# A change to a kernel

A Trainium2 kernel in raw Bass. Each change is traced through the code before it is run; then its result is given, and at the end why.

## The inputs

From the reference program:

~~~python
kernel_name = 'mk_sandwich_d2_jaxref_r8_8a5b8b'
~~~

The reference program's inputs, by name, type and shape:

~~~text
L0_attn_x: float32 [2, 512, 512]
L0_attn_Win: float32 [64, 512]
L0_attn_bin: float32 [64]
L0_attn_ln1_w: float32 [4, 64]
L0_attn_ln1_b: float32 [4, 64]
L0_attn_phz_re: float32 [4, 64]
L0_attn_phz_im: float32 [4, 64]
L0_attn_lc_re: float32 [4, 64]
L0_attn_lc_im: float32 [4, 64]
L0_attn_sc_lin: float32 [4, 64]
L0_attn_ln2_w: float32 [4, 64]
L0_attn_ln2_b: float32 [4, 64]
L0_attn_W1: float32 [4, 256, 64]
L0_attn_b1: float32 [4, 256]
L0_attn_W2: float32 [4, 64, 256]
L0_attn_b2: float32 [4, 64]
L0_attn_lnl_w: float32 [64]
L0_attn_lnl_b: float32 [64]
L0_attn_Wout: float32 [512, 64]
L0_attn_bout: float32 [512]
L0_ffn_packed_weight: int32 [512, 256]
L0_ffn_block_scales: float32 [512, 32]
L0_ffn_global_scale: float32 [1]
L0_ffn_lora_A: float32 [16, 512]
L0_ffn_lora_B: float32 [512, 16]
L1_attn_in_proj_w: float32 [512, 2048]
L1_attn_conv_w: float32 [1024, 4]
L1_attn_conv_b: float32 [1024]
L1_attn_x_proj_w: float32 [64, 1024]
L1_attn_dt_proj_w: float32 [1024, 32]
L1_attn_dt_bias: float32 [1024]
L1_attn_A_log: float32 [1024, 16]
L1_attn_D_param: float32 [1024]
L1_attn_out_proj_w: float32 [512, 1024]
L1_attn_dt_ln_w: float32 [32]
L1_attn_B_ln_w: float32 [16]
L1_attn_C_ln_w: float32 [16]
L1_ffn_w1: float32 [1792, 512]
L1_ffn_w1_scale: float32 [14, 4]
L1_ffn_w3: float32 [1792, 512]
L1_ffn_w3_scale: float32 [14, 4]
L1_ffn_w2: float32 [512, 1792]
L1_ffn_w2_scale: float32 [4, 14]
~~~

## The kernel

This version passes the check below. Parts that the changes do not touch are left out, as marked.

~~~python
from contextlib import ExitStack
import concourse.bass as bass
from concourse import mybir
F32 = mybir.dt.float32
I32 = mybir.dt.int32
ALU = mybir.AluOpType
ACT = mybir.ActivationFunctionType
AX_X = mybir.AxisListType.X
P = 128
W = 512
TOK = 1024
SEQ = 512
CH = 256
NCHUNK = TOK // CH
TB = CH // P
KT = W // P
DEPTH, DIM, DFF = 4, 64, 256
DIN, NS, RK = 1024, 16, 32
# ... lines 19 to 24 left out
DRING = 4
BRING = 3
FINE, COARSE = 32, 16
# ... lines 28 to 75 left out
    31: ["P.g11"],
}
def pieces(k, u):
    for name in AT[u]:
        who, what = name.split(".")
# ... lines 81 to 86 stand in the diff
    name = what.rstrip("0123456789")
    return name, int(what[len(name):] or 0)
SEGS = [(0, RK), (RK, RK + NS), (RK + NS, RK + 2 * NS)]
ROUNDS = range(-1, NCHUNK + 2)
def build(nc, a, out):
    ctx = ExitStack()
    with ctx:
        def sb(name, shape, dt=F32):
            return ctx.enter_context(nc.sbuf_tensor(name, shape, dt))
        def sem(name):
            return ctx.enter_context(nc.semaphore(name))
        PS = ctx.enter_context(nc.psum_tensor("PS", [P, 8, 512], F32))
        TR = (0, 1)
        MMB = (2, 3)
        GUB = (4, 5)
        YAB = (6, 7)
# ... lines 103 to 107 left out
        XR = sb("XR", [P, TOK // P, W])
        HT = sb("HT", [P, 2, KT, CH])
        XF = sb("XF", [P, KT, CH])
        LR = sb("LR", [P, TB, W])
        LP = sb("LP", [P, TB, W])
        weff = sb("weff", [P, 4, W])
        diagD = sb("diagD", [P, CT, P])
        ring = sb("ring", [P, SLOTS, 2048])
        DT = sb("DT", [P, 2, CT, CH])
        DTX = sb("DTX", [P, 2, CT, CH])
        XI = sb("XI", [P, CT, CH + 4])
        XC = sb("XC", [P, CT, CH])
        TH = sb("TH", [P, 2, CH])
        Y = sb("Y", [P, 2, TB, DIN])
        BB = sb("BB", [P, 2, 2, CH])
        DA = sb("DA", [P, DRING, HCT, CH])
        DBX = sb("DBX", [P, BRING, HCT, CH])
        H = sb("H", [P, 2, HCT, CH])
        HC = sb("HC", [P, UNITS, HCT])
        G = sb("G", [P, 2, W])
        GT = sb("GT", [P, 2, CH])
        HJ = sb("HJ", [P, 2, CH])
        SP = sb("SP", [P, TB, 64])
        SPN = sb("SPN", [P, 2, TB, 64])
        DR = sb("DR", [48, CH])
        HN = sb("HN", [P, SEQ])
        BS = sb("BS", [P, 8, TB, 6])
        MV = sb("MV", [P, 8, TB, 2])
        VE = sb("VE", [P, 8, TB])
        RS = sb("RS", [P, 8, TB])
# ... lines 138 to 140 left out
        NA = sb("NA", [P, P])
        scb = sb("scb", [P, 12 * NJ])
        cv = sb("cv", [P, CT, 3])
        XN0 = DTX[:, :, :, :].rearrange("p a c t -> p (a c t)").rearrange("p (n w) -> p n w", w=W)
        XT0 = DT[:, :, :, :].rearrange("p b (k e) t -> p b k (e t)", k=KT)
        COS = Y[:, 0, :, :].rearrange("p a (b t) -> p (a b) t", t=SEQ)
        SIN = Y[:, 1, :, :].rearrange("p a (b t) -> p (a b) t", t=SEQ)
        wk = DA[:, :, :, :].rearrange("p a c t -> p (a c t)").rearrange("p (n t) -> p n t", t=SEQ)
        wk2 = DBX[:, :, :, :].rearrange("p a c t -> p (a c t)").rearrange("p (n t) -> p n t", t=SEQ)
        hid = XC[:, :, :].rearrange("p c t -> p (c t)").rearrange("p (n t) -> p n t", t=SEQ)
        hth = H[:, :, :, :].rearrange("p a c t -> p (a c t)").rearrange("p (n t) -> p n t", t=SEQ)
        Hs, SQ, RSTD, Z, S, MR, MI = (wk[:, i, :] for i in range(7))
        T0 = wk[:, 7, :]
        UR, VI, HB = (wk2[:, i, :] for i in range(3))
        xi4 = XI[:, :, :].rearrange("p c t -> p (c t)")
        codes = LR[:, :, :].rearrange("p a t -> p (a t)").bitcast(I32).rearrange("p (h o) -> p h o", h=2)
        fieldf = LP[:, :, :].rearrange("p a t -> p (a t)").rearrange("p (h o) -> p h o", h=2)
        packed = XF[:, :, :].rearrange("p k t -> p (k t)").bitcast(I32).rearrange("p (h o) -> p h o", h=2)
        bsc = HT[:, 1, :, :].rearrange("p k t -> p (k t)").rearrange("p (h o) -> p h o", h=2)
        dtmp = wk2[:, 3:5, :]
        gsb = sb("gsb", [P, 1])
        FR = sb("FR", [P, DEPTH, FINE + 1])
        FI = sb("FI", [P, DEPTH, FINE + 1])
        CR = sb("CR", [P, DEPTH, COARSE + 1])
# ... lines 165 to 171 stand in the diff
        ident, cen_m, avg_m = C("ident"), C("cen"), C("avg")
        w1_at = BB[:, :, :, :].rearrange("p a b t -> p (a b t)")
        w2_at = G[:, 0, :]
        win_at = G[:, 1, 0:KT * DIM]
        winT = win_at.rearrange("p (k d) -> p k d", k=KT)
        w1T = w1_at.rearrange("p (l f) -> p l f", l=DEPTH)
        w2T = w2_at.rearrange("p (l f d) -> p l f d", l=DEPTH, f=2)
        woutT = wp[:, WP["wout"][0]:WP["wout"][1]]
        xpT = wp[:, WP["xp"][0]:WP["xp"][1]].rearrange("p (c e) -> p c e", c=CT)
        la_at = GT[0:16, :, :].rearrange("r a t -> r (a t)")
        loraA = la_at.rearrange("r (k i) -> r k i", k=4)
        loraB = HJ[0:16, :, :].rearrange("r a t -> r (a t)")
        dpT = lw[0:RK, :]
# ... lines 185 to 195 stand in the diff
            ffn0_prod ffn0_copied r3_stats r3_rstd x2n turned_x2 ht r2_stats r2_rstd r4_stats r4_rstd
            in_prod in_copied carry tail_kept conv conv_tanh xc
            xp_prod sp ms ms_rstd spn turned_bc dr b_stored
            dt_prod dt_split dt_log dt_ready dtx
            skip_prod skip_copied
            bb0 bb1 dbx decay states state_kept turned_h y_sum
# ... lines 202 to 206 left out
        readers = [("xt0_copied", i + 1) for i in range(8)]
# ... lines 208 to 239 left out
        def bank(name, value):
            return PS[:, MMB[mm_index[(name, value)] % 2], :]
        stream, last_use = [], {}
        for k in ROUNDS:
            for n in range(UNITS):
                for what, c in pieces(k, n):
# ... lines 246 to 249 left out
                    for it in uses:
                        if it not in last_use:
                            stream.append(it)
                        last_use[it] = (k, n)
        item = {it: q for q, it in enumerate(stream)}
# ... lines 255 to 257 left out
        def freed(kind, c, i):
            q = item[(kind, c, i)]
            return s[f"free{q % SLOTS}"], q // SLOTS + 1
        def in_done(c, m):
            return freed("ip", c, m // 2) if m % 2 else (s["in_prod"], 2 * c + m // 2 + 1)
        def z_done(c, i):
# ... lines 264 to 277 stand in the diff
            for g in range(2):
                sp.dma_start(bsc[:, g, :], a["bs"][16 * g:16 * g + 16, None, :].to_broadcast((16, 8, W))
                             ).then_inc(s["deq_in"], 16)
            sp.dma_start(gsb[:, :], a["gs"][None, :].to_broadcast((P, 1))).then_inc(s["deq_in"], 16)
            for dst, n in ((lw[:, :], "lw"), (la_at, "la"), (loraB, "lb")):
                sp.dma_start(dst, a[n]).then_inc(s["deq_in"], 16)
            sp.dma_start(scb[:, :], a["sc"][None, :].to_broadcast((P, 12 * NJ))).then_inc(s["misc_in"], 16)
            sp.dma_start(boutb[:, :], a["bout"][None, :].to_broadcast((P, W))).then_inc(s["misc_in"], 16)
            sp.dma_start(rmsb[:, :], a["rms"][None, :].to_broadcast((P, 64))).then_inc(s["misc_in"], 16)
            for j in range(NJ + 1):
                if j < NJ:
                    if j >= SLOTS:
                        sp.wait_ge(s[f"st{j % SLOTS}"], 16 * (j // SLOTS))
                    sp.dma_start(ring[:, j % SLOTS, 0:1536], a["wq"][j]).then_inc(s[f"pw{j % SLOTS}"], 16)
                if j >= 1:
                    sp.wait_ge(s["scaled"], j)
                    sp.dma_start(wsc[j - 1], ring[:, (j - 1) % SLOTS, 0:1536]).then_inc(s[f"st{(j - 1) % SLOTS}"], 16)
            for i in range(SLOTS):
                sp.wait_ge(s[f"st{i}"], 16 * len(range(i, NJ, SLOTS)))
            def fetch(q):
                kind, c, i = stream[q]
                if q >= SLOTS:
                    sp.wait_ge(*freed(*stream[q - SLOTS]))
# ... lines 301 to 304 left out
                sp.dma_start(dst, src).then_inc(s[f"ld{q % SLOTS}"], 16)
            def spread_b(c, m):
                g = 8 * c + m
                if m == 0:
                    sp.wait_ge(s["b_stored"], 16 * (c + 1))
                if g >= 2:
                    sp.wait_ge(s["dbx"], 4 * (g - 1))
# ... lines 312 to 317 left out
            for k in ROUNDS:
                for u in range(UNITS):
                    if 0 <= k < NCHUNK and u % 4 == 0 and u // 4 + 2 < NS // 2:
                        spread_b(k, u // 4 + 2)
                    for what, c in pieces(k, u):
                        if what == "turn_bc":
                            sp.wait_ge(s["dr"], c + 1)
                            sp.dma_start(b_rows[c], DR[RK:RK + NS, :]).then_inc(s["b_stored"], 16)
# ... lines 326 to 336 left out
                    for what, c in pieces(k, u):
                        if what == "result":
                            sp.wait_ge(s["result"], TB * (c + 1))
                            sp.dma_start(out.rearrange("(n p) v -> p n v", p=P)[:, TB * c:TB * c + TB, :],
                                         XR[:, TB * c:TB * c + TB, :]).then_inc(s["stored_out"], 16)
# ... lines 342 to 344 left out
            sp.wait_ge(s["stored_out"], 16 * NCHUNK)
        @block.tensor
        def _(pe):
            def turn(dst, src, srcs=4):
                for i in range(srcs):
                    last = pe.transpose(dst[:, i * P:(i + 1) * P], src(i), ident)
                return last
            def free(name, value):
                i = mm_index[(name, value)]
# ... lines 354 to 399 stand in the diff
                    if g >= 1:
                        pe.wait_ge(s["y_sum"], 2 * (g - 1) + tb + 1)
                    turn(PS[:, TR[tb], :], lambda i: H[:, g % 2, i, tb * P:(tb + 1) * P]
                         ).then_inc(s["turned_h"], 1)
            for k in ROUNDS:
                for u in range(UNITS):
                    if 0 <= k < NCHUNK:
                        scan_turn(UNITS * k + u)
                    for what, c in pieces(k, u):
# ... lines 409 to 414 stand in the diff
                                pe.matmul(bank("a_read", TB * c + tb + 1), HN[64 * b:64 * b + 64, t0:t0 + P],
                                          woutT[64 * b:64 * b + 64, :], start=True, stop=True
                                          ).then_inc(s["attn_out"], 1)
                        elif what == "turn_xn":
                            for tb in range(TB):
                                pe.wait_ge(s["xn"], TB * c + tb + 1)
                                free("xt", TB * c + tb + 1)
                                turn(bank("xt", TB * c + tb + 1),
                                     lambda e: LR[:, tb, 256 * (e // 2) + e % 2:256 * (e // 2) + 256:2]
                                     ).then_inc(s["turned_xn"], 1)
                        elif name == "ffn":
                            pe.wait_ge(s["weff_ready"], 4)
                            pe.wait_ge(s["xt"], TB * c + i + 1)
                            free("ffn0_copied", TB * c + i + 1)
                            for e in range(4):
                                last = pe.matmul(bank("ffn0_copied", TB * c + i + 1),
                                                 HT[:, c % 2, e, i * P:(i + 1) * P], weff[:, e, :],
                                                 start=e == 0, stop=e == 3)
                            last.then_inc(s["ffn0_prod"], 1)
# ... lines 434 to 439 left out
                        elif name == "in":
# ... lines 441 to 447 left out
                            for e in range(2):
                                o = ((2 * i + e) % HCT) * P
                                for kk in range(KT):
                                    last = pe.matmul(dst[:, e * CH:(e + 1) * CH], wi[:, kk, o:o + P],
                                                     HT[:, c % 2, kk, :], start=kk == 0, stop=kk == KT - 1)
                            last.then_inc(in_done(c, i)[0], 1)
                        elif what == "x_proj":
# ... lines 455 to 457 left out
                            for tb in range(TB):
                                for e in range(CT):
                                    last = pe.matmul(dst[:, 64 * tb:64 * tb + 64], XC[:, e, tb * P:(tb + 1) * P],
                                                     xpT[:, e, :], start=e == 0, stop=e == CT - 1)
                            last.then_inc(s["xp_prod"], 1)
                        elif what == "turn_bc":
# ... lines 464 to 466 left out
                            for tb in range(TB):
                                last = pe.transpose(dst[0:48, tb * P:(tb + 1) * P], SPN[:, c % 2, tb, 0:48], ident)
                            last.then_inc(s["turned_bc"], 1)
                        elif what in ("dt0", "dt1"):
                            pe.wait_ge(s["dr"], c + 1)
                            for m in (2 * i, 2 * i + 1):
                                free("dt_split", 4 * c + m + 1)
                                dst = bank("dt_split", 4 * c + m + 1)
                                for e in range(2):
                                    o = (2 * m + e) * P
                                    last = pe.matmul(dst[:, e * CH:(e + 1) * CH], dpT[:, o:o + P], DR[0:RK, :],
                                                     start=True, stop=True)
                                last.then_inc(s["dt_prod"], 1)
                        elif name == "skip":
                            pe.wait_ge(s["diag_ready"], 1)
                            for h in range(2):
                                r = 4 * c + 2 * i + h + 1
                                free("skip_copied", r)
                                for e in range(HCT):
                                    last = pe.matmul(bank("skip_copied", r)[:, e * P:(e + 1) * P],
# ... lines 487 to 489 left out
                        elif name == "z":
# ... lines 491 to 495 left out
                            for kk in range(KT):
                                last = pe.matmul(bank("z_read", 4 * c + i + 1), HT[:, c % 2, kk, tb * P:(tb + 1) * P],
# ... lines 498 to 506 left out
                        elif name == "out":
# ... lines 508 to 514 left out
                            for e in range(HCT):
                                last = pe.matmul(bank("out_copied", TB * c + tb + 1),
# ... lines 517 to 520 left out
                            elif h == 1:
                                last.then_inc(s["out_prod"], 1)
# ... lines 523 to 528 left out
                        elif name == "g":
# ... lines 530 to 535 left out
                            for e in range(2):
                                for kk in range(KT):
                                    last = pe.matmul(PS[:, GUB[g % 2], e * CH:(e + 1) * CH],
                                                     ring[:, slot, (e * KT + kk) * P:(e * KT + kk + 1) * P],
                                                     XF[:, kk, :], start=kk == 0, stop=kk == KT - 1)
                            last.then_inc(s["gu_prod"], 1)
                        elif name == "w":
# ... lines 543 to 547 left out
                            for tb in range(TB):
                                last = pe.matmul(PS[:, YAB[tb], :], HJ[:, g % 2, tb * P:(tb + 1) * P],
                                                 ring[:, slot, 1024:1536], start=i == 0, stop=i == NJ - 1)
                            last.then_inc(freed("w", c, i)[0], 1)
        @block.scalar
        def _(act):
            step = [0]
            def link(ins):
# ... lines 556 to 561 stand in the diff
            act.wait_ge(s["unit"], 1)
            link(act.activation(pz[:, 1, :], pz[:, 0, :], ACT.Ln))
# ... lines 564 to 590 stand in the diff
                if u == 0:
                    act.wait_ge(s["dt_ready"], k + 1)
                    if k == 0:
                        act.wait_ge(s["na_exp"], 1)
                if g >= DRING:
                    act.wait_ge(s["states"], g - DRING + 1)
                for i in range(HCT):
                    ct = HCT * h + i
                    last = act.activation(DA[:, g % DRING, i, :], DT[:, k % 2, ct, :], ACT.Exp,
                                          scale=NA[:, ct * NS + n:ct * NS + n + 1])
                last.then_inc(s["decay"], 1)
            for k in ROUNDS:
                for u in range(UNITS):
# ... lines 604 to 609 left out
                    for what, c in pieces(k, u):
                        name, i = parts(what)
                        if what == "turn_xn":
                            for tb in range(TB):
# ... lines 614 to 616 left out
                                if c == 1 and tb == 0:
                                    act.wait_ge(s["weff_ready"], 4)
                                act.activation(HT[:, c % 2, :, tb * P:(tb + 1) * P],
                                               bank("xt", TB * c + tb + 1).rearrange("p (k t) -> p k t", k=KT),
                                               ACT.Copy).then_inc(s["xt"], 1)
# ... lines 622 to 654 left out
                        elif what in ("dt0", "dt1"):
# ... lines 656 to 659 left out
                            for m in (2 * i, 2 * i + 1):
                                act.wait_ge(s["dt_prod"], 4 * c + m + 1)
                                src = bank("dt_split", 4 * c + m + 1)
                                for e in range(2):
# ... lines 664 to 666 left out
                                    last = act.activation(DT[:, c % 2, ct, :], src[:, e * CH:(e + 1) * CH],
# ... lines 668 to 700 left out
                        elif name == "out" and i % 2:
# ... lines 702 to 705 left out
                            if c == 0 and tb == 0:
                                act.wait_ge(s["weff_ready"], 4)
                            act.activation(LP[:, tb, :], bank("out_copied", TB * c + tb + 1), ACT.Copy
                                           ).then_inc(s["out_copied"], 1)
                        elif what == "turn_x3":
                            for tb in range(TB):
# ... lines 712 to 714 left out
                                act.activation(XF[:, :, tb * P:(tb + 1) * P],
                                               bank("xf", TB * c + tb + 1).rearrange("p (k t) -> p k t", k=KT),
                                               ACT.Copy).then_inc(s["xf"], 1)
# ... lines 718 to 724 left out
                        elif what == "y_done":
                            act.wait_ge(*freed("w", c, NJ - 1))
                            act.wait_ge(s["turned_x3"], TB * (c + 1))
                            for tb in range(TB):
                                act.activation(LP[:, tb, :], PS[:, YAB[tb], :], ACT.Copy).then_inc(s["y_copied"], 1)
        @block.gpsimd
        def _(pool):
            step = [0]
            def link(ins):
                step[0] += 1
                ins.then_inc(s["pool_step"], 1)
                pool.wait_ge(s["pool_step"], step[0])
            link(pool.memset(half[:, :], -0.5))
            pool.memset(cv[:, :, :], 0.0)
            link(pool.memset(HC[:, :, :], 0.0))
            pool.wait_ge(s["cst_in"], 16)
# ... lines 741 to 748 stand in the diff
            pool.wait_ge(s["misc_in"], 48)
            for j in range(NJ):
                pool.wait_ge(s[f"pw{j % SLOTS}"], 16 * (j // SLOTS + 1))
                w = ring[:, j % SLOTS, 0:1536].rearrange("p (q m) -> p q m", q=12)
                pool.tensor_tensor(w, w, scb[:, 12 * j:12 * j + 12][:, :, None].to_broadcast((P, 12, P)), ALU.mult
# ... lines 754 to 767 left out
            def keep(g):
                pool.wait_ge(s["states"], g + 1)
                pool.tensor_copy(HC[:, g % UNITS, :], H[:, g % 2, :, CH - 1]).then_inc(s["state_kept"], 1)
# ... lines 771 to 795 left out
        def _(dve):
            step = [0]
            def mark(ins):
                step[0] += 1
                ins.then_inc(s["dve_step"], 1)
            def settle():
                dve.wait_ge(s["dve_step"], step[0])
            def link(ins):
                mark(ins)
                settle()
            def tt(o, x, y, op):
                return dve.tensor_tensor(o, x, y, op)
            def ts(o, x, s1, s2, op0, op1=None):
                return dve.tensor_scalar(o, x, s1, s2, op0) if op1 is None else dve.tensor_scalar(o, x, s1, s2, op0, op1)
            def stt(o, x, sc, y, op0, op1):
                return dve.scalar_tensor_tensor(o, x, sc, y, op0, op1)
            def stats(src, i, eps, done):
                for tb in range(TB):
                    mark(dve.bn_stats(BS[:, i, tb, :], src(tb)))
                settle()
                for tb in range(TB):
                    mark(dve.bn_aggr(MV[:, i, tb, :], BS[:, i, tb, :]))
                settle()
                ts(VE[:, i, :], MV[:, i, :, 1], eps, None, ALU.add).then_inc(s[done], 1)
            def normalise(dst, src, i, tb):
                return ts(dst, src, MV[:, i, tb, 0:1], RS[:, i, tb:tb + 1], ALU.subtract, ALU.mult)
            dve.wait_ge(s["cst_in"], 16)
            re, im = C("phz_re"), C("phz_im")
            mark(tt(pz[:, 2, :], re, re, ALU.mult))
            mark(tt(pz[:, 3, :], im, im, ALU.mult))
            settle()
            link(tt(pz[:, 4, :], pz[:, 2, :], pz[:, 3, :], ALU.add))
# ... lines 828 to 834 stand in the diff
                link(tt(pz[:, 9, :], pz[:, 9, :], pz[:, 0, :], ALU.mult))
                link(ts(pz[:, 9, :], pz[:, 9, :], -0.5, 1.5, ALU.mult, ALU.add))
                link(tt(pz[:, 1, :], pz[:, 1, :], pz[:, 9, :], ALU.mult))
            tt(pz[:, 7, :], pz[:, 4, :], pz[:, 1, :], ALU.mult).then_inc(s["unit"], 1)
            link(tt(pz[:, 10, :], pz[:, 1, :], pz[:, 5, :], ALU.mult))
            for F in (FR, CR):
                mark(dve.memset(F[:, :, 0:1], 1.0))
            for F in (FI, CI):
                mark(dve.memset(F[:, :, 0:1], 0.0))
            mark(tt(FR[:, :, 1], re, pz[:, 10, :], ALU.mult))
            mark(tt(FI[:, :, 1], im, pz[:, 10, :], ALU.mult))
            settle()
# ... lines 847 to 853 left out
            def cmul(outs, x, y, shape):
                (xr, xi), (yr, yi) = x, y
                n = 1
                for d in shape:
                    n *= d
                tmp = [t[:, 0:n] for t in tt4]
                if len(shape) == 2:
                    tmp = [t.rearrange("p (a b) -> p a b", a=shape[0]) for t in tmp]
                mark(tt(tmp[0], xr, yr, ALU.mult))
                mark(tt(tmp[1], xi, yi, ALU.mult))
                mark(tt(tmp[2], xr, yi, ALU.mult))
                mark(tt(tmp[3], xi, yr, ALU.mult))
                settle()
                mark(tt(outs[0], tmp[0], tmp[1], ALU.subtract))
                mark(tt(outs[1], tmp[2], tmp[3], ALU.add))
                settle()
            def powers(R, I, top):
                m = 1
                while m < top:
                    bc = (P, DEPTH, m)
                    cmul((R[:, :, m + 1:2 * m + 1], I[:, :, m + 1:2 * m + 1]),
# ... lines 875 to 969 stand in the diff
                dve.wait_ge(s["dbx"], g + 1)
                if g >= 2:
                    dve.wait_ge(s["turned_h"], 2 * (g - 1))
                    dve.wait_ge(s["state_kept"], g - 1)
                for i in range(HCT):
                    first = HC[:, u, i:i + 1] if k % 2 else 0.0
                    last = dve.tensor_tensor_scan(H[:, g % 2, i, :], DA[:, g % DRING, i, :], DBX[:, g % BRING, i, :],
                                                  first, ALU.mult, ALU.add)
                last.then_inc(s["states"], 1)
            def add_y(g):
# ... lines 980 to 983 left out
                for tb in range(TB):
# ... lines 985 to 989 left out
                    stt(y, PS[:, TR[tb], :], cn, y, ALU.mult, ALU.add).then_inc(s["y_sum"], 1)
# ... lines 991 to 1133 left out
    one = np.zeros((P, P), np.float32)
# ... lines 1135 to 1153 left out
    packed = v[F0 + "packed_weight"].astype(np.int32).T.reshape(2, P, W)
# ... lines 1155 to 1174 left out
~~~

## The check

Each version is built for the chip and then run in the instruction-level simulator with its race detector on. The run must end, and the outputs must be finite and agree with the reference within bounds. A version can fail by a data race, a semaphore race, a deadlock, NaN or inf, wrong values, a read of memory that it has not written, or a refusal by the build. The simulator fills memory that was never written with NaN and refuses most reads of bytes that still belong to an earlier tile.

## Change 1, to the kernel above

~~~diff
--- before.py
+++ after.py
@@ -81,6 +81,16 @@
         c = k + {"R": 1, "P": -1, "Q": -2}[who]
         if 0 <= c < NCHUNK:
             yield what, c
+STEPS0 = [(l, what) for l in range(DEPTH) for what in ("cen1", "var1", "exp1", "mix", "cen2", "var2", "hide", "ffn")]
+STEPS0 += [(DEPTH, "cen1"), (DEPTH, "var1")]
+LAG = 4
+ORDER0 = []
+for _i in range(len(STEPS0) + LAG):
+    for _h in (0, 1):
+        if 0 <= _i - LAG * _h < len(STEPS0):
+            ORDER0.append(STEPS0[_i - LAG * _h] + (_h,))
+PAIRS0 = (0, 2, 1, 3)
+UNPACK = 16
 RSTD_OF = {"a_norm": ("r1", 0), "x1": ("r2", 1), "f_stats": ("r3", 2), "x2": ("r4", 3),
            "o_stats": ("p5", 4), "x3": ("p6", 5), "y_stats": ("p7", 6)}
 def parts(what):
@@ -165,7 +175,7 @@
         CI = sb("CI", [P, DEPTH, COARSE + 1])
         tt4 = [xi4[:, i * 512:(i + 1) * 512] for i in range(4)]
         pz = sb("pz", [P, 16, DEPTH])
-        b1h = sb("b1h", [P, 8])
+        b1n = sb("b1n", [P, 8])
         def C(name, i=None):
             lo, hi = CST[name]
             return cst[:, lo:hi] if i is None else cst[:, lo + i:lo + i + 1]
@@ -185,11 +195,12 @@
         convw = C("conv_w").rearrange("p (c k) -> p c k", c=CT)
         wsc = nc.dram_tensor("w_scaled", (NJ, P, 1536), F32, kind="Internal").ap()
         b_rows = nc.dram_tensor("b_rows", (NCHUNK, NS, CH), F32, kind="Internal").ap()
-        names = """cst_in x_in0 x_in1 w_in deq_in misc_in
+        names = """cst_in x_in0 x_in1 x_in2 x_in3 w_in deq_in misc_in
             pw0 pw1 pw2 scaled st0 st1 st2
             unit tables table_in half_set
-            ln0_stats ln0_rstd xn0 xn0_turned xt0_copied h_in
-            h_new centred squared variance rstd0 normed tanh0 hidden_sum hidden ffn_sum hn
+            ln0_stats ln0_rstd xn0 xn0_turned xt0_copied h_in powers
+            h_new0 centred0 squared0 variance0 rstd0 normed0 exped0 clamped0 sigmoid0 hidden_sum0 hidden0 ffn_sum0 hn0
+            h_new1 centred1 squared1 variance1 rstd1 normed1 exped1 clamped1 sigmoid1 hidden_sum1 hidden1 ffn_sum1 hn1
             lora_prod weff_ready diag_ready na_ready na_exp
             ld0 ld1 ld2 free0 free1 free2
             attn_out a_read r1_stats r1_rstd xn turned_xn xt
@@ -264,14 +275,20 @@
             return freed("ip", c, 2 + i // 2) if i % 2 else (s["z_prod"], 2 * c + i // 2 + 1)
         def out_done(c, tb):
             return freed("op", c, 1) if tb else (s["out_prod"], c + 1)
+        NB = [PS[:, h, 0:CH] for h in range(2)]
+        VB = [PS[:, h, CH:2 * CH] for h in range(2)]
+        HID = [PS[:, 4 + 2 * h:6 + 2 * h, :].rearrange("p f (b t) -> p f b t", b=2) for h in range(2)]
+        def half_cols(h):
+            return slice(h * CH, (h + 1) * CH)
         block = ctx.enter_context(nc.Block())
         @block.sync
         def _(sp):
             sp.dma_start(cst[:, :], a["cst"]).then_inc(s["cst_in"], 16)
-            for b in range(2):
-                sp.dma_start(XR[:, 4 * b:4 * b + 4, :],
-                             a["x"].rearrange("(n p) v -> p n v", p=P)[:, 4 * b:4 * b + 4, :]
-                             ).then_inc(s[f"x_in{b}"], 16)
+            for h in range(2):
+                for b in range(2):
+                    n = 4 * b + 2 * h
+                    sp.dma_start(XR[:, n:n + 2, :], a["x"].rearrange("(n p) v -> p n v", p=P)[:, n:n + 2, :]
+                                 ).then_inc(s[f"x_in{2 * b + h}"], 16)
             for dst, n in ((w1_at, "w1"), (w2_at, "w2"), (win_at, "win"), (wp[:, :], "wp")):
                 sp.dma_start(dst, a[n]).then_inc(s["w_in"], 16)
             sp.dma_start(packed, a["packed"].rearrange("h p o -> p h o")).then_inc(s["deq_in"], 16)
@@ -354,46 +371,49 @@
                 if i >= 2:
                     pe.wait_ge(s[readers[i - 2][0]], readers[i - 2][1])
             pe.wait_ge(s["cst_in"], 16)
-            for t in range(TOK // P):
-                pe.wait_ge(s["xn0"], t + 1)
-                free("xt0_copied", t + 1)
-                turn(bank("xt0_copied", t + 1), lambda i: XN0[:, t, i * P:(i + 1) * P]).then_inc(s["xn0_turned"], 1)
+            for i in range(TOK // P):
+                t = 2 * PAIRS0[i // 2] + i % 2
+                pe.wait_ge(s["xn0"], i + 1)
+                free("xt0_copied", i + 1)
+                turn(bank("xt0_copied", i + 1), lambda e: XN0[:, t, e * P:(e + 1) * P]).then_inc(s["xn0_turned"], 1)
             pe.wait_ge(s["w_in"], 64)
-            pe.wait_ge(s["xt0_copied"], 8)
-            for b in range(2):
-                for kk in range(KT):
-                    last = pe.matmul(PS[64 * b:64 * b + 64, 0, :], winT[:, kk, :], XT0[:, b, kk, :],
-                                     start=kk == 0, stop=kk == KT - 1)
-            last.then_inc(s["h_in"], 1)
-            def norm0(i):
-                pe.wait_ge(s["h_new"], i + 1)
-                pe.matmul(PS[:, 0, :], cen_m, Hs, start=True, stop=True).then_inc(s["centred"], 1)
-                pe.wait_ge(s["squared"], i + 1)
-                pe.matmul(PS[:, 1, :], avg_m, SQ, start=True, stop=True).then_inc(s["variance"], 1)
-            for l in range(DEPTH):
-                norm0(2 * l)
-                if l == 1:
-                    pe.wait_ge(s["deq_in"], 16 * 7)
-                    for i in range(4):
-                        free("weff_ready", i + 1)
-                        pe.matmul(bank("weff_ready", i + 1), loraA[:, i, :], loraB, start=True, stop=True
-                                  ).then_inc(s["lora_prod"], 1)
-                norm0(2 * l + 1)
-                pe.wait_ge(s["normed"], 3 * l + 3)
+            for h in range(2):
+                pe.wait_ge(s["xt0_copied"], 4 * (h + 1))
                 for b in range(2):
+                    for kk in range(KT):
+                        last = pe.matmul(NB[h][64 * b:64 * b + 64, :], winT[:, kk, :],
+                                         XT0[:, b, kk, half_cols(h)], start=kk == 0, stop=kk == KT - 1)
+                last.then_inc(s["h_in"], 1)
+            for l, what, h in ORDER0:
+                at = half_cols(h)
+                if what in ("cen1", "cen2"):
+                    i = 2 * l + (what == "cen2")
+                    pe.wait_ge(s[f"h_new{h}"], i + 1)
+                    pe.matmul(NB[h], cen_m, Hs[:, at], start=True, stop=True).then_inc(s[f"centred{h}"], 1)
+                elif what in ("var1", "var2"):
+                    i = 2 * l + (what == "var2")
+                    pe.wait_ge(s[f"squared{h}"], i + 1)
+                    pe.matmul(VB[h], avg_m, SQ[:, at], start=True, stop=True).then_inc(s[f"variance{h}"], 1)
+                    if l == 2 and what == "var2" and h == 0:
+                        pe.wait_ge(s["deq_in"], 16 * 7)
+                        for i in range(4):
+                            free("weff_ready", i + 1)
+                            pe.matmul(bank("weff_ready", i + 1), loraA[:, i, :], loraB, start=True, stop=True
+                                      ).then_inc(s["lora_prod"], 1)
+                elif what == "hide":
+                    pe.wait_ge(s[f"normed{h}"], 2 * l + 2)
                     for f in range(2):
-                        if l:
-                            pe.wait_ge(s["hidden"], 4 * (l - 1) + 2 * b + f + 1)
-                        pe.matmul(PS[:, 4 + 2 * b + f, :], w1T[64 * b:64 * b + 64, l, f * P:(f + 1) * P],
-                                  Z[64 * b:64 * b + 64, :], start=True, stop=True).then_inc(s["hidden_sum"], 1)
-                for b in range(2):
-                    for f in range(2):
-                        pe.wait_ge(s["hidden"], 4 * l + 2 * b + f + 1)
-                        last = pe.matmul(PS[64 * b:64 * b + 64, 1, :], w2T[:, l, f, :], hid[:, 2 * b + f, :],
-                                         start=f == 0, stop=f == 1)
-                last.then_inc(s["ffn_sum"], 1)
-            norm0(2 * DEPTH)
-            pe.wait_ge(s["hn"], 1)
+                        for b in range(2):
+                            last = pe.matmul(HID[h][:, f, b, :], w1T[64 * b:64 * b + 64, l, f * P:(f + 1) * P],
+                                             Z[64 * b:64 * b + 64, at], start=True, stop=True)
+                        last.then_inc(s[f"hidden_sum{h}"], 1)
+                elif what == "ffn":
+                    for b in range(2):
+                        for f in range(2):
+                            pe.wait_ge(s[f"hidden{h}"], 2 * l + f + 1)
+                            last = pe.matmul(VB[h][64 * b:64 * b + 64, :], w2T[:, l, f, :], hid[:, 2 * b + f, at],
+                                             start=f == 0, stop=f == 1)
+                    last.then_inc(s[f"ffn_sum{h}"], 1)
             def scan_turn(g):
                 pe.wait_ge(s["states"], g + 1)
                 for tb in range(TB):
@@ -409,6 +429,7 @@
                         name, i = parts(what)
                         b = c // 2
                         if what == "attn_out":
+                            pe.wait_ge(s[f"hn{c % 2}"], 1)
                             for tb in range(TB):
                                 free("a_read", TB * c + tb + 1)
                                 t0 = (c % 2) * CH + tb * P
@@ -556,6 +577,9 @@
                 step[0] += 1
                 ins.then_inc(s["act_step"], 1)
                 act.wait_ge(s["act_step"], step[0])
+            act.add_instruction(mybir.InstLoadActFuncSet(
+                name=nc.get_next_instruction_name(), act_func_set_id=6, ins=[], outs=[],
+                engine=mybir.EngineType.Activation))
             act.wait_ge(s["cst_in"], 16)
             link(act.activation(NA[:, :], C("A_log"), ACT.Exp))
             act.mul(NA[:, :], NA[:, :], -1.0).then_inc(s["na_exp"], 1)
@@ -564,27 +588,39 @@
             act.activation(pz[:, 1, :], pz[:, 1, :], ACT.Exp, scale=-0.5).then_inc(s["table_in"], 1)
             act.wait_ge(s["unit"], 2)
             act.activation(pz[:, 8, :], pz[:, 7, :], ACT.Exp, scale=-2.0).then_inc(s["table_in"], 1)
-            for t in range(TOK // P):
-                act.wait_ge(s["xn0_turned"], t + 1)
+            for i in range(TOK // P):
+                t = 2 * PAIRS0[i // 2] + i % 2
+                act.wait_ge(s["xn0_turned"], i + 1)
                 act.activation(XT0[:, t // 4, :, (t % 4) * P:(t % 4 + 1) * P],
-                               bank("xt0_copied", t + 1).rearrange("p (k t) -> p k t", k=KT), ACT.Copy
+                               bank("xt0_copied", i + 1).rearrange("p (k t) -> p k t", k=KT), ACT.Copy
                                ).then_inc(s["xt0_copied"], 1)
-            def norm0(i):
-                act.wait_ge(s["centred"], i + 1)
-                act.activation(SQ, PS[:, 0, :], ACT.Square).then_inc(s["squared"], 1)
-                act.wait_ge(s["variance"], i + 1)
-                link(act.activation(RSTD, PS[:, 1, :], ACT.Ln, bias=C("eps")))
-                act.activation(RSTD, RSTD, ACT.Exp, scale=-0.5).then_inc(s["rstd0"], 1)
-            for l in range(DEPTH):
-                norm0(2 * l)
-                act.wait_ge(s["normed"], 3 * l + 2)
-                act.activation(T0, Z, ACT.Tanh, scale=0.5).then_inc(s["tanh0"], 1)
-                norm0(2 * l + 1)
-                for m in range(4):
-                    act.wait_ge(s["hidden_sum"], 4 * l + m + 1)
-                    act.activation(hth[:, m, :], PS[:, 4 + m, :], ACT.Tanh, scale=0.5,
-                                   bias=b1h[:, 2 * l + m % 2:2 * l + m % 2 + 1]).then_inc(s["tanh0"], 1)
-            norm0(2 * DEPTH)
+            for l, what, h in ORDER0:
+                at = half_cols(h)
+                if what in ("cen1", "cen2"):
+                    act.wait_ge(s[f"centred{h}"], 2 * l + (what == "cen2") + 1)
+                    act.activation(SQ[:, at], NB[h], ACT.Square).then_inc(s[f"squared{h}"], 1)
+                elif what in ("var1", "var2"):
+                    act.wait_ge(s[f"variance{h}"], 2 * l + (what == "var2") + 1)
+                    link(act.activation(RSTD[:, at], VB[h], ACT.Ln, bias=C("eps")))
+                    act.activation(RSTD[:, at], RSTD[:, at], ACT.Exp, scale=-0.5).then_inc(s[f"rstd{h}"], 1)
+                elif what == "exp1":
+                    act.wait_ge(s[f"normed{h}"], 2 * l + 1)
+                    act.activation(T0[:, at], Z[:, at], ACT.Exp, scale=-1.0).then_inc(s[f"exped{h}"], 1)
+                elif what == "mix":
+                    act.wait_ge(s[f"clamped{h}"], 3 * l + 1)
+                    link(act.activation(T0[:, at], T0[:, at], ACT.Ln, bias=1.0))
+                    act.activation(T0[:, at], T0[:, at], ACT.Exp, scale=-1.0).then_inc(s[f"sigmoid{h}"], 1)
+                elif what == "hide":
+                    for f in range(2):
+                        act.wait_ge(s[f"hidden_sum{h}"], 2 * l + f + 1)
+                        act.activation(hth[:, f::2, at], HID[h][:, f, :, :], ACT.Exp, scale=-1.0,
+                                       bias=b1n[:, 2 * l + f:2 * l + f + 1]).then_inc(s[f"exped{h}"], 1)
+                elif what == "ffn":
+                    for f in range(2):
+                        act.wait_ge(s[f"clamped{h}"], 3 * l + 2 + f)
+                        link(act.activation(hth[:, f::2, at], hth[:, f::2, at], ACT.Ln, bias=1.0))
+                        act.activation(hth[:, f::2, at], hth[:, f::2, at], ACT.Exp, scale=-1.0
+                                       ).then_inc(s[f"sigmoid{h}"], 1)
             def decays(g):
                 k, u = g // UNITS, g % UNITS
                 n, h = u // 2, u % 2
@@ -741,8 +777,24 @@
             def rstd(st, v, dst, src, n, done):
                 pool.wait_ge(s[st], v)
                 pool.tensor_tensor(dst, src, half[:, 0:n], ALU.pow).then_inc(s[done], 1)
-            for i in range(4):
-                rstd("ln0_stats", i + 1, RS[:, i, :], VE[:, i, :], TB, "ln0_rstd")
+            for i, j in enumerate(PAIRS0):
+                rstd("ln0_stats", i + 1, RS[:, j, :], VE[:, j, :], TB, "ln0_rstd")
+            pool.wait_ge(s["powers"], 1)
+            for l in range(DEPTH):
+                shape = (P, COARSE, FINE)
+                cr = CR[:, l, 0:COARSE][:, :, None].to_broadcast(shape)
+                ci = CI[:, l, 0:COARSE][:, :, None].to_broadcast(shape)
+                fr = FR[:, l, 0:FINE][:, None, :].to_broadcast(shape)
+                fi = FI[:, l, 0:FINE][:, None, :].to_broadcast(shape)
+                cos_l, sin_l, t_cos, t_sin = (t.rearrange("p (a b) -> p a b", a=COARSE)
+                                              for t in (COS[:, l, :], SIN[:, l, :], tt4[0], tt4[1]))
+                pool.tensor_tensor(cos_l, cr, fr, ALU.mult)
+                pool.tensor_tensor(sin_l, cr, fi, ALU.mult)
+                pool.tensor_tensor(t_cos, ci, fi, ALU.mult)
+                link(pool.tensor_tensor(t_sin, ci, fr, ALU.mult))
+                pool.tensor_tensor(cos_l, cos_l, t_cos, ALU.subtract)
+                pool.tensor_tensor(sin_l, sin_l, t_sin, ALU.add).then_inc(s["tables"], 1)
+                pool.wait_ge(s["tables"], l + 1)
             for ct in range(CT):
                 last = pool.tensor_scalar(diagD[:, ct, :], ident, C("D", ct), None, ALU.mult)
             last.then_inc(s["diag_ready"], 1)
@@ -828,7 +880,7 @@
             ts(pz[:, 0, :], pz[:, 4, :], 1e-19, None, ALU.max).then_inc(s["unit"], 1)
             mark(ts(pz[:, 5, :], pz[:, 4, :], 1e-19, None, ALU.is_gt))
             mark(ts(pz[:, 6, :], pz[:, 4, :], 1e-19, None, ALU.is_le))
-            mark(ts(b1h[:, :], C("b1"), 0.5, None, ALU.mult))
+            ts(b1n[:, :], C("b1"), -1.0, None, ALU.mult).then_inc(s["half_set"], 1)
             dve.wait_ge(s["table_in"], 1)
             for _ in range(2):
                 link(tt(pz[:, 9, :], pz[:, 1, :], pz[:, 1, :], ALU.mult))
@@ -875,95 +927,107 @@
                          (R[:, :, 1:m + 1], I[:, :, 1:m + 1]),
                          (R[:, :, m:m + 1].to_broadcast(bc), I[:, :, m:m + 1].to_broadcast(bc)), (DEPTH, m))
                     m *= 2
-            for i in range(4):
-                if i % 2 == 0:
-                    dve.wait_ge(s[f"x_in{i // 2}"], 16)
-                stats(lambda tb: XR[:, 2 * i + tb, :], i, 1e-5, "ln0_stats")
-            for i in range(4):
+            for j in PAIRS0:
+                dve.wait_ge(s[f"x_in{j}"], 16)
+                stats(lambda tb: XR[:, 2 * j + tb, :], j, 1e-5, "ln0_stats")
+            for i, j in enumerate(PAIRS0):
                 dve.wait_ge(s["ln0_rstd"], i + 1)
                 for tb in range(TB):
-                    normalise(XN0[:, 2 * i + tb, :], XR[:, 2 * i + tb, :], i, tb).then_inc(s["xn0"], 1)
+                    normalise(XN0[:, 2 * j + tb, :], XR[:, 2 * j + tb, :], j, tb).then_inc(s["xn0"], 1)
             powers(FR, FI, FINE)
             mark(dve.tensor_copy(CR[:, :, 1], FR[:, :, FINE]))
             link(dve.tensor_copy(CI[:, :, 1], FI[:, :, FINE]))
             powers(CR, CI, COARSE)
-            def table(l):
-                shape = (P, COARSE, FINE)
-                cr = CR[:, l, 0:COARSE][:, :, None].to_broadcast(shape)
-                ci = CI[:, l, 0:COARSE][:, :, None].to_broadcast(shape)
-                fr = FR[:, l, 0:FINE][:, None, :].to_broadcast(shape)
-                fi = FI[:, l, 0:FINE][:, None, :].to_broadcast(shape)
-                cmul((COS[:, l, :].rearrange("p (a b) -> p a b", a=COARSE),
-                      SIN[:, l, :].rearrange("p (a b) -> p a b", a=COARSE)), (cr, ci), (fr, fi), (COARSE, FINE))
             cmul((pz[:, 13, :], pz[:, 14, :]), (C("lc_re"), C("lc_im")), (FR[:, :, 1], FI[:, :, 1]), (DEPTH,))
             link(ts(pz[:, 14, :], pz[:, 14, :], -1.0, None, ALU.mult))
-            dve.wait_ge(s["h_in"], 1)
-            ts(Hs, PS[:, 0, :], C("bin"), None, ALU.add).then_inc(s["h_new"], 1)
-            def unpack(par):
-                if par == 0:
-                    dve.wait_ge(s["deq_in"], 16 * 7)
+            ts(pz[:, 15, :], pz[:, 12, :], 1.0, None, ALU.mult).then_inc(s["powers"], 1)
+            for h in range(2):
+                dve.wait_ge(s["h_in"], h + 1)
+                ts(Hs[:, half_cols(h)], NB[h], C("bin"), None, ALU.add).then_inc(s[f"h_new{h}"], 1)
+            def unpack(step):
+                par, step = step // 8, step % 8
                 w = weff[:, :, :].rearrange("p (h e) o -> p e h o", e=2)[:, par, :, :]
-                link(ts(codes, packed, 4 * par, 7, ALU.logical_shift_right, ALU.bitwise_and))
-                mark(ts(w, codes, 0.5, None, ALU.mult))
-                mark(ts(fieldf, codes, 4.0, 0.0, ALU.subtract, ALU.max))
-                mark(ts(dtmp, codes, 6.0, 0.0, ALU.subtract, ALU.max))
                 settle()
-                link(stt(w, fieldf, 0.5, w, ALU.mult, ALU.add))
-                mark(tt(w, w, dtmp, ALU.add))
-                mark(ts(codes, packed, 4 * par + 3, 1, ALU.logical_shift_right, ALU.bitwise_and))
-                settle()
-                mark(ts(fieldf, codes, -2.0, 1.0, ALU.mult, ALU.add))
-                link(tt(dtmp, bsc, w, ALU.mult))
-                link(tt(w, dtmp, fieldf, ALU.mult))
-                link(ts(w, w, gsb[:, 0:1], None, ALU.mult))
-            def add_lora(i):
-                dve.wait_ge(s["lora_prod"], i + 1)
-                tt(weff[:, i, :], weff[:, i, :], bank("weff_ready", i + 1), ALU.add).then_inc(s["weff_ready"], 1)
-            for l in range(DEPTH):
-                table(l)
-                dve.wait_ge(s["rstd0"], 2 * l + 1)
-                tt(S, PS[:, 0, :], RSTD, ALU.mult).then_inc(s["normed"], 1)
-                dve.wait_ge(s["normed"], 3 * l + 1)
-                if l:
-                    dve.wait_ge(s["hidden_sum"], 4 * l)
-                ts(Z, S, C("ln1_w", l), C("ln1_b", l), ALU.mult, ALU.add).then_inc(s["normed"], 1)
-                dve.wait_ge(s["tanh0"], 5 * l + 1)
-                link(stt(S, T0, 1.0, Z, ALU.add, ALU.mult))
-                mark(stt(MR, S, 0.5, COS[:, l, :], ALU.mult, ALU.mult))
-                mark(stt(MI, S, 0.5, SIN[:, l, :], ALU.mult, ALU.mult))
-                settle()
-                decay = pz[:, 12, l:l + 1].to_broadcast((P, SEQ))
-                mark(dve.tensor_tensor_scan(UR, decay, MR, pz[:, 13, l:l + 1], ALU.mult, ALU.add))
-                mark(dve.tensor_tensor_scan(VI, decay, MI, pz[:, 14, l:l + 1], ALU.mult, ALU.add))
-                settle()
-                mark(tt(UR, UR, COS[:, l, :], ALU.mult))
-                mark(tt(VI, VI, SIN[:, l, :], ALU.mult))
-                settle()
-                link(tt(UR, UR, VI, ALU.add))
-                stt(Hs, UR, C("scl", l), Hs, ALU.mult, ALU.add).then_inc(s["h_new"], 1)
-                dve.wait_ge(s["h_new"], 2 * l + 2)
-                mark(ts(HB, Hs, C("b2", l), None, ALU.add))
-                if l == 0:
-                    unpack(0)
-                    unpack(1)
-                if l == 1:
-                    for i in range(4):
-                        add_lora(i)
-                dve.wait_ge(s["rstd0"], 2 * l + 2)
-                link(tt(S, PS[:, 0, :], RSTD, ALU.mult))
-                ts(Z, S, C("ln2_w", l), C("ln2_b", l), ALU.mult, ALU.add).then_inc(s["normed"], 1)
-                for m in range(4):
-                    bias = C("b1", 2 * l + m % 2)
-                    dve.wait_ge(s["tanh0"], 5 * l + 2 + m)
-                    link(stt(hth[:, m, :], PS[:, 4 + m, :], bias, hth[:, m, :], ALU.add, ALU.mult))
-                    if l:
-                        dve.wait_ge(s["ffn_sum"], l)
-                    stt(hid[:, m, :], PS[:, 4 + m, :], bias, hth[:, m, :], ALU.add, ALU.add).then_inc(s["hidden"], 1)
-                dve.wait_ge(s["ffn_sum"], l + 1)
-                stt(Hs, PS[:, 1, :], 0.5, HB, ALU.mult, ALU.add).then_inc(s["h_new"], 1)
-            dve.wait_ge(s["rstd0"], 2 * DEPTH + 1)
-            link(tt(S, PS[:, 0, :], RSTD, ALU.mult))
-            ts(HN[:, :], S, C("lnl_w"), C("lnl_b"), ALU.mult, ALU.add).then_inc(s["hn"], 1)
+                if step == 0:
+                    if par == 0:
+                        dve.wait_ge(s["deq_in"], 16 * 7)
+                    mark(ts(codes, packed, 4 * par, 7, ALU.logical_shift_right, ALU.bitwise_and))
+                elif step == 1:
+                    mark(ts(w, codes, 0.5, None, ALU.mult))
+                    mark(ts(fieldf, codes, 4.0, 0.0, ALU.subtract, ALU.max))
+                elif step == 2:
+                    mark(ts(dtmp, codes, 6.0, 0.0, ALU.subtract, ALU.max))
+                elif step == 3:
+                    mark(stt(w, fieldf, 0.5, w, ALU.mult, ALU.add))
+                elif step == 4:
+                    mark(tt(w, w, dtmp, ALU.add))
+                    mark(ts(codes, packed, 4 * par + 3, 1, ALU.logical_shift_right, ALU.bitwise_and))
+                elif step == 5:
+                    mark(ts(fieldf, codes, -2.0, 1.0, ALU.mult, ALU.add))
+                    mark(tt(dtmp, bsc, w, ALU.mult))
+                elif step == 6:
+                    mark(tt(w, dtmp, fieldf, ALU.mult))
+                else:
+                    mark(ts(w, w, gsb[:, 0:1], None, ALU.mult))
+            unpacked = 0
+            for l, what, h in ORDER0:
+                at = half_cols(h)
+                if what in ("cen1", "cen2"):
+                    continue
+                if what in ("var1", "var2"):
+                    i = 2 * l + (what == "var2")
+                    dve.wait_ge(s[f"rstd{h}"], i + 1)
+                    link(tt(S[:, at], NB[h], RSTD[:, at], ALU.mult))
+                    if l == DEPTH:
+                        ts(HN[:, at], S[:, at], C("lnl_w"), C("lnl_b"), ALU.mult, ALU.add).then_inc(s[f"hn{h}"], 1)
+                    else:
+                        ln = "ln" + what[-1]
+                        ts(Z[:, at], S[:, at], C(ln + "_w", l), C(ln + "_b", l), ALU.mult, ALU.add
+                           ).then_inc(s[f"normed{h}"], 1)
+                elif what == "exp1":
+                    dve.wait_ge(s[f"exped{h}"], 3 * l + 1)
+                    ts(T0[:, at], T0[:, at], 1e18, None, ALU.min).then_inc(s[f"clamped{h}"], 1)
+                elif what == "mix":
+                    dve.wait_ge(s[f"sigmoid{h}"], 3 * l + 1)
+                    link(tt(S[:, at], T0[:, at], Z[:, at], ALU.mult))
+                    if h == 0:
+                        dve.wait_ge(s["tables"], l + 1)
+                    mark(tt(MR[:, at], S[:, at], COS[:, l, at], ALU.mult))
+                    mark(tt(MI[:, at], S[:, at], SIN[:, l, at], ALU.mult))
+                    settle()
+                    decay = pz[:, 12, l:l + 1].to_broadcast((P, CH))
+                    first = [pz[:, 13, l:l + 1], pz[:, 14, l:l + 1]] if h == 0 else [UR[:, CH - 1:CH], VI[:, CH - 1:CH]]
+                    mark(dve.tensor_tensor_scan(UR[:, at], decay, MR[:, at], first[0], ALU.mult, ALU.add))
+                    mark(dve.tensor_tensor_scan(VI[:, at], decay, MI[:, at], first[1], ALU.mult, ALU.add))
+                    settle()
+                    mark(tt(MR[:, at], UR[:, at], COS[:, l, at], ALU.mult))
+                    mark(tt(MI[:, at], VI[:, at], SIN[:, l, at], ALU.mult))
+                    settle()
+                    link(tt(MR[:, at], MR[:, at], MI[:, at], ALU.add))
+                    stt(Hs[:, at], MR[:, at], C("scl", l), Hs[:, at], ALU.mult, ALU.add).then_inc(s[f"h_new{h}"], 1)
+                    dve.wait_ge(s[f"h_new{h}"], 2 * l + 2)
+                    mark(ts(HB[:, at], Hs[:, at], C("b2", l), None, ALU.add))
+                elif what == "hide":
+                    for f in range(2):
+                        dve.wait_ge(s[f"exped{h}"], 3 * l + 2 + f)
+                        ts(hth[:, f::2, at], hth[:, f::2, at], 1e18, None, ALU.min).then_inc(s[f"clamped{h}"], 1)
+                else:
+                    for f in range(2):
+                        dve.wait_ge(s[f"sigmoid{h}"], 3 * l + 2 + f)
+                        stt(hid[:, f::2, at], HID[h][:, f, :, :], C("b1", 2 * l + f), hth[:, f::2, at],
+                            ALU.add, ALU.mult).then_inc(s[f"hidden{h}"], 1)
+                    dve.wait_ge(s[f"ffn_sum{h}"], l + 1)
+                    settle()
+                    tt(Hs[:, at], VB[h], HB[:, at], ALU.add).then_inc(s[f"h_new{h}"], 1)
+                if l < 2 and unpacked < UNPACK:
+                    unpack(unpacked)
+                    unpacked += 1
+                if l == 3 and h == 0 and what in ("var1", "exp1", "mix", "var2"):
+                    i = ("var1", "exp1", "mix", "var2").index(what)
+                    if i == 0:
+                        settle()
+                    dve.wait_ge(s["lora_prod"], i + 1)
+                    tt(weff[:, i, :], weff[:, i, :], bank("weff_ready", i + 1), ALU.add).then_inc(s["weff_ready"], 1)
             def scan(g):
                 k, u = g // UNITS, g % UNITS
                 dve.wait_ge(s["decay"], g + 1)
~~~

### Trace

1. Inventory, in diff order.
 - Step list: STEPS0, ORDER0 with LAG 4, PAIRS0, UNPACK.
 - `b1h` becomes `b1n`. Semaphores are split per half: `x_in0..3`, `h_new0/1` and the rest; `powers` is new.
 - NB[h] and VB[h] are the two halves of bank h. HID[h] is banks 4+2h and 5+2h. x arrives in four DMAs.
 - PE: transposes follow PAIRS0, prologue matmuls go per half, lora matmuls move to `l == 2`, `var2`, h 0. `attn_out` waits on `hn{c % 2}`.
 - ACT: table-set load; Exp/Ln in place of Tanh.
 - Pool: rstd in PAIRS0 order, and it now builds COS/SIN, with tt4[0], tt4[1] as temporaries.
 - DVE: b1n, PAIRS0, `powers`, unpack in 16 steps, the ORDER0 loop, lora adds at `l == 3`.

2. x loads. n = 4b+2h, semaphore 2b+h, so x_in0..3 cover blocks 0-1, 2-3, 4-5, 6-7. DVE waits `x_in{j}` and reads 2j, 2j+1. For j=2, blocks 4,5 pair with x_in2 (b=1, h=0). PE index i=2 gives t=4, written third by DVE because PAIRS0[1]=2. Copies 1..4 fill t = 0,1,4,5, which are columns 0:256 of both batches, and PE half 0 waits for 4. This agrees.

3. Pool tables. Are XI temporaries still in use by DVE? `powers` is incremented after the last `cmul` and its settles, and Pool waits for 1. The four products end with `link(...t_sin...)`; each Q7 core runs its own instructions in order, so that completion covers the earlier three. `pool.wait_ge(s["tables"], l + 1)` guards reuse of t_cos and t_sin. DVE waits `tables` l+1 before COS. Could Pool block DVE in a cycle? `ln0_rstd` comes before Pool's wait on `powers`, and DVE needs nothing else from Pool before giving it. Closed.

4. b1n. DVE writes it with an increment of `half_set`. ACT reads it only after `hidden_sum{h}`, which follows `normed{h}`, a later DVE instruction in a strict FIFO. Ordered.

5. Banks 0 and 1. `var` waits `squared{h}`, so ACT has left NB[h]. DVE reads NB[h] after `rstd{h}`, hence after the variance matmul and ACT's linked Ln. `ffn` writes VB[h] after `hidden{h}`, later than that DVE read. `cen` waits `h_new{h}`, incremented by the instruction that read VB[h]. The ffn groups are opened one after another on PE, so no `start` clears an open partial sum. Nothing collides between engines.

6. HID[h]. For each f, b=0 uses rows 0:64 and b=1 rows 64:128, both into bank 4+2h+f, columns 0:256 and 256:512, back to back. The Trainium skill's PSUM page says writes from different row tiles into one bank at once collide. The older form gave each b its own banks. Whether PE queue order is accepted by the simulator's detector is not shown; this remains a possible hazard.

7. Unpack. Each step starts with `settle()`. Step 1 reads codes from step 0; step 3 reads fieldf and w; step 4 overwrites codes after step 1 and 2 readers have finished; steps 5 to 7 chain through settles. Non-cen entries with l < 2 number 2·2·6 = 24, so all 16 steps run. The `settle()` at l 3, `var1` covers the last. weff is complete before the adds.

8. State scan. Half 1 starts from UR[:, 255] and VI[:, 255]. Half 0 of the next layer comes eight positions later, half 1 of this layer four, so those columns still hold layer l. The outputs go to MR and MI, so UR is not overwritten by the products.

9. Lora timing. PE, at l=2 `var2` h=0, runs
 `for i in range(4): free("weff_ready", i + 1); pe.matmul(bank("weff_ready", i + 1), ...)`.
 `bank` is `MMB[mm_index % 2]`, just two banks, 2 and 3. `free` waits for `readers[i - 2]`. The list starts with eight `xt0_copied` entries; the lines appending the rest are left out, but four consecutive products in two alternating banks make the reader two places before the third product `("weff_ready", 1)`.
 - i=0: waits `xt0_copied` 7, met.
 - i=1: waits `xt0_copied` 8, met.
 - i=2: waits `weff_ready` >= 1.
 - i=3: would wait `weff_ready` >= 2.

10. Who increments `weff_ready`? Only `tt(weff[:, i, :], ... bank("weff_ready", i + 1), ALU.add).then_inc(s["weff_ready"], 1)`, now under `if l == 3 and h == 0`, first at `var1`. Before reaching it in that same entry DVE executes `dve.wait_ge(s["rstd0"], 7)` (i = 2·3, plus 1). ACT gives rstd0 its seventh increment only after `variance0` >= 7.

11. PE's count of `variance0` at the lora point: l=0 gives 2, l=1 gives 4, l=2 `var1` and `var2` give 6. The seventh is l=3 `var1`, later in the PE stream than the lora loop. Also the l=2 `hide` and `ffn` of half 0 are later. PE executes matmuls in program order, so nothing passes the blocked wait.

12. Could the other half help? DVE's half 1 entries never touch `weff_ready`, and their matmuls sit behind the same PE wait. In the passing code the loop was at l == 1 between `norm0(2)` and `norm0(3)`, while DVE called `add_lora` before waiting `rstd0` 4, so the wait was met. Here the cycle is PE → weff_ready 1 → DVE at l=3 `var1` → rstd0 7 → ACT → variance0 7 → PE. It closes on every schedule.

13. Weighing. The row-tile sharing of step 6 comes earlier in time but is only possible, since it depends on how PE-to-PE writes are judged. The cycle of steps 9 to 12 is certain given the two-bank rotation. The forecast is a hang: PE stops at the third lora product, and the other engines run dry behind it.

Verdict before the run: it deadlocks (chance of passing: 6 in 100).

### Result

The version failed with a data race.

~~~text
PsumBankConflict: PSUM bank conflict (core 0): PE WRITE(PS) and the earlier PE WRITE(PS) both use PSUM bank 4, partitions 0-31, and nothing orders them: the earlier instruction is PE instruction #55 and engine PE is only synchronized with PE instructions through #53. PSUM collision: two Tensor Engine matmuls from different row tiles (stationary operands at SBUF partitions 0 and 64, tiling mode 64x128) write the same PSUM bank quadrant (partitions 0-127 and 0-127) without ordering. The PE array runs different row tiles of one tiling mode concurrently; on trn2 this is NRT error 1004 (PSUM_COLLISION) at 4 or more fp32 columns per matmul and silently wrong sums at 1-2 columns.
Prior Instruction I-448 :  PE Matmult wait:S[normed0]>=2 out=[dt.float32@PS_set+2048:[[4096, 128], [1, 256]]] in=[dt.float32@DA_set+1536:[[4096, 64], [1, 256]], dt.float32@BB_set:[[1024, 64], [1, 128]]] start_tensor_calc=True stop_tensor_calc=True tile_size=(64, 128) tile_position=(0, 0) 
Current Instruction I-449 :  PE Matmult out=[dt.float32@PS_set+2304:[[4096, 128], [1, 256]]] in=[dt.float32@DA_set+263680:[[4096, 64], [1, 256]], dt.float32@BB_set+65536:[[1024, 64], [1, 128]]] start_tensor_calc=True stop_tensor_calc=True tile_size=(64, 128) tile_position=(64, 0)  update:S[hidden_sum0]++1
~~~

## Trying a fix

Step 6 found it: I-448 and I-449 are the b=0 and b=1 `hide` products for f=0, row tiles 0 and 64, both in bank 4 at columns 0 and 256. Banks must follow b, with ACT waiting for both f. The cycle of steps 9 to 12, likely hidden behind, is mended too.

~~~diff
--- before.py
+++ after.py
@@ -278,5 +278,5 @@
         NB = [PS[:, h, 0:CH] for h in range(2)]
         VB = [PS[:, h, CH:2 * CH] for h in range(2)]
-        HID = [PS[:, 4 + 2 * h:6 + 2 * h, :].rearrange("p f (b t) -> p f b t", b=2) for h in range(2)]
+        HID = [PS[:, 4 + 2 * h:6 + 2 * h, :].rearrange("p b (f t) -> p f b t", f=2) for h in range(2)]
         def half_cols(h):
             return slice(h * CH, (h + 1) * CH)
@@ -395,10 +395,4 @@
                     pe.wait_ge(s[f"squared{h}"], i + 1)
                     pe.matmul(VB[h], avg_m, SQ[:, at], start=True, stop=True).then_inc(s[f"variance{h}"], 1)
-                    if l == 2 and what == "var2" and h == 0:
-                        pe.wait_ge(s["deq_in"], 16 * 7)
-                        for i in range(4):
-                            free("weff_ready", i + 1)
-                            pe.matmul(bank("weff_ready", i + 1), loraA[:, i, :], loraB, start=True, stop=True
-                                      ).then_inc(s["lora_prod"], 1)
                 elif what == "hide":
                     pe.wait_ge(s[f"normed{h}"], 2 * l + 2)
@@ -415,4 +409,11 @@
                                              start=f == 0, stop=f == 1)
                     last.then_inc(s[f"ffn_sum{h}"], 1)
+                if l == 3 and h == 0 and what in ("var1", "exp1", "mix", "var2"):
+                    i = ("var1", "exp1", "mix", "var2").index(what)
+                    if i == 0:
+                        pe.wait_ge(s["deq_in"], 16 * 7)
+                    free("weff_ready", i + 1)
+                    pe.matmul(bank("weff_ready", i + 1), loraA[:, i, :], loraB, start=True, stop=True
+                              ).then_inc(s["lora_prod"], 1)
             def scan_turn(g):
                 pe.wait_ge(s["states"], g + 1)
@@ -613,5 +614,5 @@
                 elif what == "hide":
                     for f in range(2):
-                        act.wait_ge(s[f"hidden_sum{h}"], 2 * l + f + 1)
+                        act.wait_ge(s[f"hidden_sum{h}"], 2 * l + 2)
                         act.activation(hth[:, f::2, at], HID[h][:, f, :, :], ACT.Exp, scale=-1.0,
                                        bias=b1n[:, 2 * l + f:2 * l + f + 1]).then_inc(s[f"exped{h}"], 1)
~~~

Each HID bank now takes one row tile. ACT's first read waits for all four products, so PE writes none of its banks then; `hth` and `hid` keep their b order. Each lora product stands at the entry where DVE adds it, and the third and fourth wait only for adds made at earlier entries. Reads spanning two banks are new. The main risk is an unseen ordering fault in the left-out rounds. Chance of passing: 77 in 100.

The patched version passed the check.

The pass confirms that row tiles with a bank each satisfy the detector, and that the run ends with the lora products interleaved; no chip ran it. The bank split cures the collision. It gives up ACT's start on f=0 while PE still works on f=1, and the lora products leave the l=2 `var2` entry for four entries of l=3. No run tested the bank split or the lora move alone, so the deadlock was never shown and its mend is not proven necessary.

## Why change 1 failed

The rule comes from the message, and the PSUM page of the Trainium skill agrees: matmuls of different row tiles of one tiling mode may not write one bank quadrant unordered, and PE queue order does not separate them.

The kernel before the change wrote `PS[:, 4 + 2 * b + f, :]`, so each b had its own banks.

A chip would be harmed: the same page reports measured error 1004 from 4 columns up, and here there are 256.

The trace in hindsight. Step 6 reached the exact place, banks and row tiles, then dropped it: "Whether PE queue order is accepted by the simulator's detector is not shown; this remains a possible hazard." The PSUM page puts the ordering of such writes on software. The two matmuls stand adjacent with no wait between them, so the hazard holds on every schedule.

Step 13 repeats the error by ranking it as "only possible". It also comes at l=0, long before the lora loop at l=2.

The cycle of steps 9 to 12 is likely real, but it rests on a reader order that stands in lines left out. It was not run, since the check stopped earlier. In the patched version each product is issued at the l=3 entry where DVE adds it, after the `variance0` increment that DVE's first add depends on, so the cycle as traced cannot form.

Step 5 gives a wrong reason for `cen2`: the `h_new` increment it waits for comes from the `mix` update of `Hs`, which reads no PSUM. Its conclusion stands, because DVE's read of `NB[h]` at `var1` was linked before that. The reason also misses `cen1` at l=0, whose `h_new` increment comes from the instruction that read `NB[h]`; that read is the one it has to follow.

To carry over. When a change repacks PSUM outputs, list for each bank the start partition of every stationary operand that writes it; two row tiles of one tiling mode (here SBUF partitions 0 and 64) in one bank quadrant need a wait or an explicit drain between them, because TensorE queue order is not enough.
